# A change to a kernel

A Trainium2 kernel in raw Bass. Each change is traced through the code before it is run; then its result is given, and at the end why.

## The inputs

The reference program's inputs, by name, type and shape:

~~~text
r_bottom_mlp_out: float32 [2048, 128]
ids: int32 [2048, 27]
tbl_0: float32 [1000, 128]
tbl_1: float32 [12500, 128]
tbl_2: float32 [1000, 128]
tbl_3: float32 [1000, 128]
tbl_4: float32 [125000, 128]
tbl_5: float32 [1000, 128]
tbl_6: float32 [1250, 128]
tbl_7: float32 [1250, 128]
tbl_8: float32 [1000, 128]
tbl_9: float32 [1250, 128]
tbl_10: float32 [1000, 128]
tbl_11: float32 [12500, 128]
tbl_12: float32 [1000, 128]
tbl_13: float32 [12500, 128]
tbl_14: float32 [1000, 128]
tbl_15: float32 [1250, 128]
tbl_16: float32 [1250, 128]
tbl_17: float32 [1000, 128]
tbl_18: float32 [1000, 128]
tbl_19: float32 [12500, 128]
tbl_20: float32 [1250, 128]
tbl_21: float32 [1250, 128]
tbl_22: float32 [1250, 128]
tbl_23: float32 [12500, 128]
tbl_24: float32 [1000, 128]
tbl_25: float32 [1250, 128]
tbl_26: float32 [1000, 128]
W_top1: float32 [607, 512]
b_top1: float32 [512]
W_top2: float32 [512, 256]
b_top2: float32 [256]
W_top3: float32 [256, 1]
~~~

## The kernel

This version passes the check below.

~~~python
import concourse.bass as bass
from concourse import mybir
from contextlib import ExitStack
BATCH, FEATURES, D = 2048, 27, 128
SMALL_VOCAB = 1000
ONEHOT_TABLES = 8
BLOCK, HALF, TILE = 512, 256, 128
TILES = BLOCK // TILE
HEAD, FULL = -1, BATCH // BLOCK - 1
LAST = FULL
BLOCKS = FULL + 2
PAD = 32
GROUP = 4
JG = BLOCK // GROUP
PG = FEATURES - 1
PAIRS = FEATURES * PG // 2
CHUNK = PAIRS // 3
H1, H2 = 512, 256
HIGH, LOW = 0, 1
def at_block(i, b):
    return isinstance(i, int) and i == b
def half_width(i):
    return at_block(i, HEAD) or at_block(i, LAST)
def before(i, per_block):
    return 0 if at_block(i, HEAD) else i * per_block + per_block // 2
def groups(i):
    return JG // 2 if half_width(i) else JG
def items(i):
    return GROUP * groups(i)
def slots(vocabs):
    onehot = [f for f in range(FEATURES) if vocabs[f] == SMALL_VOCAB][:ONEHOT_TABLES]
    gathered = [f for f in range(FEATURES) if f not in onehot]
    return gathered, onehot
def pair_rows(order):
    rows = []
    for f in range(1, FEATURES):
        for g in range(f):
            a, b = max(order[f], order[g]), min(order[f], order[g])
            rows.append(D + a * (a - 1) // 2 + b)
    return rows
def dlrm_tower(nc, bottom, ids, ids_onehot, tables, w_bottom_a, w_pairs, w_bottom_b, b1, w2, b2, w3, out):
    fp32, fp32r, i32 = mybir.dt.float32, mybir.dt.float32r, mybir.dt.int32
    ALU = mybir.AluOpType
    ACT = mybir.ActivationFunctionType
    gathered, onehot = slots([t.shape[0] for t in tables])
    NG, NO = len(gathered), len(onehot)
    VB = 8
    VP = SMALL_VOCAB // VB
    VP_A = VP // 16 * 16
    FQ = 4
    TQ = (NG + FQ - 1) // FQ
    RAWS = 5
    OP = NO // 2
    assert NO % 2 == 0 and VP <= 128
    def hot_use(half, p, bank):
        return [(("hot", half, p), bank)]
    def tile_use(t, first_bank):
        return [(("tile", t, u), (first_bank + u) % 2) for u in range(TQ)]
    first, inner = tile_use(2, 0)[:2], [(use, (1 - b)) for use, b in tile_use(2, 0)[2:]]
    build_plan = (hot_use(0, 0, 0) + hot_use(0, 1, 1) + tile_use(0, 0) + hot_use(0, 2, 1) + hot_use(0, 3, 0)
                  + tile_use(1, 1) + first
                  + inner[0:1] + hot_use(1, 0, 0) + inner[1:2] + hot_use(1, 1, 1) + inner[2:3] + hot_use(1, 2, 0)
                  + hot_use(1, 3, 1) + tile_use(3, 0))
    LATE_PAIRS = range(1, OP)
    tile0 = [(("tile", 0, u), 1) for u in range(TQ)]
    tile0[3] = (tile0[3][0], 0)
    last_plan = (tile0[0:2] + hot_use(0, 0, 0) + tile0[2:] + hot_use(0, 1, 0) + hot_use(0, 2, 1) + hot_use(0, 3, 0)
                 + tile_use(1, 1))
    BUILDS = len(build_plan)
    assert OP == 4 and TQ == 5
    def plan(i):
        return last_plan if at_block(i, LAST) else build_plan
    def bank_slots(u):
        return range(u * FQ, min((u + 1) * FQ, NG))
    def nth(i, *use):
        return [u for u, _ in plan(i)].index(use)
    def bank_of(i, s):
        return plan(i)[s][1]
    def tile_end(i, t):
        return nth(i, "tile", t, TQ - 1) + 1
    def hot_end(i, half, p):
        return nth(i, "hot", half, p) + 1
    HOTS = 2 * 2 * NO
    GB = 8
    GU = TILE // GROUP // GB
    GRAMS = TILES * GU
    GC = GROUP * PG
    GR = (GROUP - 1) * PAD + PG
    RB = 4
    RG = (PG + RB - 1) // RB
    M1, M2 = H1 // 128, H2 // 128
    USE_R, USE_G, USE_X = 0, 1, 1 + RG
    USE_1 = USE_X + 3
    USE_2 = USE_1 + M1
    USE_Y = USE_2 + M2
    DENSE = USE_Y + 1
    reader = ["dve"] + ["dve" if u % 2 == 0 else "act" for u in range(RG)] + ["dve"] * 3 + ["dve"] * M1 + ["act"] * M2 + ["act"]
    HIGHS = 1 + 3 + M1
    assert DENSE % 2 == 0 and len(reader) == DENSE
    def read_by(engine, upto):
        return reader[:upto].count(engine)
    ctx = ExitStack()
    with ctx:
        def sb(name, shape, dt):
            return ctx.enter_context(nc.sbuf_tensor(name, shape, dt))
        def sem(name):
            return ctx.enter_context(nc.semaphore(name))
        KIB = 1024
        arena_at = (nc.sbuf_base + 31) // 32 * 32
        arena = sb("arena", [128, 20 * KIB // 4], fp32)
        weight_arena_at = (nc.sbuf_base + 31) // 32 * 32
        weight_arena = sb("weight_arena", [128, 12 * KIB // 4], fp32)
        def in_arena(name, shape, dt, at):
            return nc.alloc_sbuf_tensor_at(name, shape, dt, offset=arena_at + at)
        def in_weight_arena(name, shape, dt, at):
            return nc.alloc_sbuf_tensor_at(name, shape, dt, offset=weight_arena_at + at)
        raw = in_arena("raw", [128, RAWS, VB * D], fp32, 0)
        w1p_raw = in_weight_arena("w1p_raw", [CHUNK, 3, H1], fp32, 0)
        w1b_raw = in_weight_arena("w1b_raw", [128, H1], fp32, 6 * KIB)
        w2_raw = in_weight_arena("w2_raw", [128, M1, H2], fp32, 8 * KIB)
        pairT = in_weight_arena("pairT", [CHUNK, 2, 3, BLOCK], fp32r, 0)
        gram = in_arena("gram", [GR, PG, JG], fp32, 0)
        h1 = in_arena("h1", [128, 2, M1, BLOCK], fp32r, 0)
        h2 = in_arena("h2", [128, M2, BLOCK], fp32, 16 * KIB)
        embT = sb("embT", [128, HALF, PAD], fp32)
        rows = sb("rows", [128, 2, NG * D], fp32)
        idx = sb("idx", [128, TILES, FEATURES], i32)
        table_at = (nc.sbuf_base + 31) // 32 * 32
        table = sb("table", [128, NO, 2, VB * D], fp32r)
        late_rows = nc.alloc_sbuf_tensor_at("late_rows", [128, 2, NO - 2, D], fp32,
                                            offset=table_at + 2 * 2 * VB * D * 4)
        assert 2 * (NO - 2) * D <= 2 * VB * D
        id_raw = sb("id_raw", [128, 2, 2, HALF], i32)
        hot = sb("hot", [128, 2, 2, VB // 2, HALF], fp32r)
        vocab_i = sb("vocab_i", [128, VB], i32)
        vocab = sb("vocab", [128, VB], fp32)
        ident = sb("ident", [128, 128], fp32)
        packed = sb("packed", [128, GROUP, PAIRS], fp32)
        w1b_more = packed[:, 0:2, 0:H1 // 2]
        bot = sb("bot", [128, GROUP, D], fp32)
        botT = sb("botT", [128, 2, BLOCK], fp32r)
        w1p = sb("w1p", [CHUNK, 2, 3, H1], fp32r)
        w1b = sb("w1b", [128, 2, H1], fp32r)
        w2s = sb("w2s", [128, 2, M1, H2], fp32r)
        w3s = sb("w3s", [128, M2], fp32)
        b1s = sb("b1s", [128, M1], fp32)
        b2s = sb("b2s", [128, M2], fp32)
        y = sb("y", [1, BLOCK], fp32)
        ps_build = [ctx.enter_context(nc.psum_tensor(f"ps_build{i}", [128, 512], fp32)) for i in range(2)]
        ps_gram = [ctx.enter_context(nc.psum_tensor(f"ps_gram{i}", [128, 1024], fp32)) for i in range(2)]
        ps_dense = [ctx.enter_context(nc.psum_tensor(f"ps_dense{i}", [128, 512], fp32)) for i in range(2)]
        consts_made = sem("consts_made")
        weights_in = sem("weights_in")
        idx_in = [sem(f"idx_in{t}") for t in range(TILES)]
        rows_in = [[sem(f"rows_in{s}_{u}") for u in range(TQ)] for s in range(2)]
        late_in = [sem(f"late_in{p}") for p in range(OP)]
        raw_in = [sem(f"raw_in{s}") for s in range(RAWS)]
        id_in = [sem(f"id_in{s}") for s in range(2)]
        bot_in = sem("bot_in")
        pad_set = sem("pad_set")
        table_high = sem("table_high")
        table_low = sem("table_low")
        w1b_added = sem("w1b_added")
        weights_high = sem("weights_high")
        weights_low = sem("weights_low")
        loads_begun = sem("loads_begun")
        gathers_begun = sem("gathers_begun")
        hot_made = sem("hot_made")
        hot_used = sem("hot_used")
        built = sem("built")
        emb_done = sem("emb_done")
        grammed = sem("grammed")
        gram_dve = sem("gram_dve")
        gram_act = sem("gram_act")
        densed = sem("densed")
        relu_done = sem("relu_done")
        high_made = sem("high_made")
        dense_dve = sem("dense_dve")
        dense_act = sem("dense_act")
        dve_step = sem("dve_step")
        out_done = sem("out_done")
        dense_read = {"dve": dense_dve, "act": dense_act}
        WEIGHT_LOADS = 7
        FIRST_STEPS = [(0, (0, 1), 0), (1, (0,), 1), (1, (1,), 2), (2, (0,), 3), (2, (1,), 4), (3, (0, 1), None)]
        def second_steps(i, half):
            more = half == 0 and not half_width(i)
            return [(u, (0, 1), u - 1 if more and u in (1, 2) else None) for u in range(GU)]
        def gram_pieces(t, u, k):
            rows_k = slice(PAD * k, min(PAD * (k + 1), GR))
            src = ps_gram[u % 2][rows_k, :].rearrange("p (h c) -> p h c", h=2)
            src = src[:, :, 0:GB // 2 * GC].rearrange("p h (g c) -> p c h g", g=GB // 2)[:, k * PG:(k + 1) * PG]
            j = (t * GU + u) * GB
            dst = gram[rows_k, :, j:j + GB].rearrange("p f (h g) -> p f h g", h=2)
            return dst, src
        all_banks = ps_dense + [b[:, h * 512:(h + 1) * 512] for b in ps_gram for h in (0, 1)] + ps_build
        def dense_ring(i):
            return all_banks if at_block(i, LAST) else ps_dense
        def dense_at(i, w):
            return dense_ring(i)[w % len(dense_ring(i))]
        def pack_pieces(i, u):
            J = groups(i)
            for n in range(u * RB, min((u + 1) * RB, PG)):
                f = n + 1
                at = f * (f - 1) // 2
                src = dense_at(i, USE_G + u)[0:J, (n % RB) * 128:(n % RB + 1) * 128]
                yield packed[0:J, :, at:at + f], src.rearrange("p (k g) -> p k g", k=GROUP)[:, :, 0:f]
        block = ctx.enter_context(nc.Block())
        @block.sync
        def _(sp):
            def load_idx(at, t):
                sp.dma_start(idx[:, t, :], ids[bass.ds(at + t * TILE, TILE), :]).then_inc(idx_in[t], 16)
            def load_ids(at, n):
                half, p = n // OP, n % OP
                src = ids_onehot[2 * p:2 * p + 2, bass.ds(at + half * HALF, HALF)]
                sp.dma_start(id_raw[:, n % 2, :, :], src.unsqueeze(0).broadcast_to([128, 2, HALF])).then_inc(id_in[n % 2], 16)
            def load_bottom(i, at):
                src = bottom[bass.ds(at, items(i)), :].rearrange("(j k) d -> j k d", k=GROUP)
                sp.dma_start(bot[0:groups(i), :, :], src).then_inc(bot_in, 16)
            def load_table(q):
                src = tables[onehot[q]].rearrange("(p v) d -> p (v d)", v=VB)
                sp.dma_start(raw[0:VP_A, q % RAWS, :], src[0:VP_A, :]).then_inc(raw_in[q % RAWS], 16)
                sp.dma_start(raw[VP_A:VP, q % RAWS, :], src[VP_A:VP, :]).then_inc(raw_in[q % RAWS], 16)
            def store(i, at):
                sp.wait_ge(dense_act, read_by("act", DENSE) * (i + 2))
                sp.sem_inc(loads_begun, 1)
                sp.dma_start(out[bass.ds(at, items(i)), :].rearrange("b o -> o b"), y[:, 0:items(i)]).then_inc(out_done, 16)
            def next_idx(i, at, t):
                for u in range(TQ):
                    sp.wait_ge(rows_in[t % 2][u], 16 * len(bank_slots(u)) * (2 * i + t // 2))
                    sp.sem_inc(loads_begun, 1)
                load_idx(at, t)
            def next_ids(i, at, n):
                sp.wait_ge(hot_made, before(i, HOTS) + 4 * (n - 1))
                sp.sem_inc(loads_begun, 1)
                load_ids(at, n)
            def next_bottom(i, at):
                sp.wait_ge(densed, DENSE * i + USE_R + 1)
                sp.sem_inc(loads_begun, 1)
                load_bottom(i, at)
            load_idx(0, 0)
            load_ids(0, 0)
            load_table(0)
            load_table(1)
            load_ids(0, 1)
            load_table(2)
            load_table(3)
            load_idx(0, 1)
            load_table(4)
            load_idx(HALF, 2)
            load_idx(HALF, 3)
            for q in range(RAWS, NO):
                sp.wait_ge(table_low, q - RAWS + 1)
                load_table(q)
            load_bottom(HEAD, 0)
            for n in range(2, OP):
                next_ids(HEAD, 0, n)
            for t in range(2):
                for u in range(TQ):
                    sp.wait_ge(rows_in[t][u], 16 * len(bank_slots(u)))
                load_idx(HALF, t)
                next_ids(0, HALF, t)
            next_bottom(0, HALF)
            for n in range(2, OP + 1):
                next_ids(0, HALF, n)
            store(HEAD, 0)
            for n in range(OP + 1, 2 * OP):
                next_ids(0, HALF, n)
            with sp.Fori(1, FULL) as i:
                at = sp.snap(i * BLOCK + HALF)
                at_before = sp.snap(i * BLOCK - HALF)
                next_idx(i, at, 0)
                next_idx(i, at, 1)
                next_idx(i, at, 2)
                next_ids(i, at, 0)
                next_ids(i, at, 1)
                next_idx(i, at, 3)
                next_bottom(i, at)
                for n in range(2, OP + 1):
                    next_ids(i, at, n)
                store(i - 1, at_before)
                for n in range(OP + 1, 2 * OP):
                    next_ids(i, at, n)
            last = BATCH - HALF
            next_idx(LAST, last, 0)
            next_idx(LAST, last, 1)
            next_ids(LAST, last, 0)
            next_bottom(LAST, last)
            store(LAST - 1, last - BLOCK)
            store(LAST, last)
            sp.wait_ge(out_done, 16 * BLOCKS)
        @block.gpsimd
        def _(pool):
            nc.gpsimd.iota(vocab_i[:, :], pattern=[[1, VB]], base=0, channel_multiplier=VB).then_inc(consts_made, 1)
            nc.gpsimd.memset(ident[:, :], 0.0).then_inc(consts_made, 1)
            pool.wait_ge(consts_made, 2)
            nc.gpsimd.affine_select(out=ident[:, :], in_=ident[:, :], compare_op=ALU.not_equal, fill=1.0, base=0,
                                    pattern=[[-1, 128]], channel_multiplier=1).then_inc(consts_made, 1)
            def gather(i, t):
                pool.wait_ge(idx_in[t], 16 * (i + (2 if t < 2 else 1)))
                for u in range(TQ):
                    if t >= 2:
                        pool.wait_ge(built, before(i, BUILDS) + nth(i, "tile", t - 2, u) + 1)
                    elif at_block(i, 0):
                        pool.wait_ge(built, nth(HEAD, "tile", t, u) + 1)
                    elif not at_block(i, HEAD):
                        pool.wait_ge(built, before(i - 1, BUILDS) + nth(i - 1, "tile", t + 2, u) + 1)
                    pool.sem_inc(gathers_begun, 1)
                    for s in bank_slots(u):
                        f = gathered[s]
                        nc.gpsimd.indirect_dma_start(
                            rows[:, t % 2, s * D:(s + 1) * D], None, tables[f],
                            bass.IndirectOffsetOnAxis(idx[:, t, f:f + 1], 0)).then_inc(rows_in[t % 2][u], 16)
            for t in range(2):
                gather(HEAD, t)
            for t in range(TILES):
                gather(0, t)
            with pool.Fori(1, FULL) as i:
                for t in range(TILES):
                    gather(i, t)
            gather(LAST, 0)
            pool.wait_ge(idx_in[1], 16 * (LAST + 2))
            pool.wait_ge(built, before(LAST - 1, BUILDS) + hot_end(LAST - 1, 1, 1))
            for p in LATE_PAIRS:
                for t in range(2):
                    for q in (2 * p, 2 * p + 1):
                        f = onehot[q]
                        nc.gpsimd.indirect_dma_start(
                            late_rows[:, t, q - 2, :], None, tables[f],
                            bass.IndirectOffsetOnAxis(idx[:, t, f:f + 1], 0)).then_inc(late_in[p], 16)
            gather(LAST, 1)
        @block.vector
        def _(dve):
            def low_part(dst, whole, high):
                return nc.vector.tensor_tensor(dst, whole, high.bitcast(fp32), ALU.subtract)
            def split_table(q):
                dve.wait_ge(table_high, q + 1)
                low_part(table[0:VP, q, LOW, :], raw[0:VP, q % RAWS, :], table[0:VP, q, HIGH, :]).then_inc(table_low, 1)
            def make_hot(i, half, p, parts=range(4)):
                n = half * OP + p
                if 0 in parts:
                    dve.wait_ge(id_in[n % 2], 16 * (before(i, OP) + n // 2 + 1))
                for part in parts:
                    q, v0 = part // 2, part % 2
                    if part < 3:
                        if not (at_block(i, HEAD) and n == 0):
                            dve.wait_ge(hot_used, 3 * (before(i, 2 * OP) + n - 1) + part + 1)
                    elif n > 0:
                        dve.wait_ge(built, before(i, BUILDS) + hot_end(i, (n - 1) // OP, (n - 1) % OP))
                    elif at_block(i, 0):
                        dve.wait_ge(built, hot_end(HEAD, 0, OP - 1))
                    elif not at_block(i, HEAD):
                        dve.wait_ge(built, before(i - 1, BUILDS) + hot_end(i - 1, 1, OP - 1))
                    for v in range(VB // 2):
                        row = v0 * VB // 2 + v
                        last = nc.vector.tensor_scalar(hot[0:VP, q, v0, v, :], id_raw[0:VP, n % 2, q, :],
                                                       vocab[0:VP, row:row + 1], None, ALU.is_equal)
                    last.then_inc(hot_made, 1)
            def empty_gram(i, t, u):
                dve.wait_ge(grammed, before(i, GRAMS) + t * GU + u + 1)
                for k in (0, 1):
                    last = nc.vector.tensor_copy(*gram_pieces(t, u, k))
                last.then_inc(gram_dve, 1)
            def pairs_of_half(i, half, next_hot):
                for n in range(2 * GU):
                    empty_gram(i, 2 * half + n // GU, n % GU)
                    if next_hot and n % 2:
                        make_hot(*next_hot, [n // 2])
            def dense_low(i, w, high_n, dst, high, rows_used=128):
                dve.wait_ge(high_made, HIGHS * (i + 1) + high_n + 1)
                low_part(dst, dense_at(i, w)[0:rows_used, 0:items(i)], high).then_inc(dense_dve, 1)
            def pack(i, u):
                dve.wait_ge(densed, DENSE * (i + 1) + USE_G + u + 1)
                for dst, src in pack_pieces(i, u):
                    last = nc.vector.tensor_copy(dst, src)
                last.then_inc(dense_dve, 1)
            def dense(i, hots):
                for u in range(0, RG, 2):
                    pack(i, u)
                    hots(1, u // 2)
                for c in range(3):
                    dense_low(i, USE_X + c, 1 + c, pairT[:, LOW, c, 0:items(i)], pairT[:, HIGH, c, 0:items(i)], CHUNK)
                hots(2, 0)
                for m in range(M1):
                    if m < 3:
                        hots(2, m + 1)
                    dense_low(i, USE_1 + m, 4 + m, h1[:, LOW, m, 0:items(i)], h1[:, HIGH, m, 0:items(i)])
            def add_w1b():
                dve.wait_ge(weights_in, 16 * WEIGHT_LOADS)
                halves = w1b_raw[:, :].rearrange("p (a b) -> p a b", a=2)
                nc.vector.tensor_tensor(halves, halves, w1b_more, ALU.add).then_inc(w1b_added, 1)
            def split_weights():
                dve.wait_ge(weights_high, 3)
                low_part(w1p[:, LOW, :, :], w1p_raw[:, :, :], w1p[:, HIGH, :, :]).then_inc(weights_low, 1)
                low_part(w1b[:, LOW, :], w1b_raw[:, :], w1b[:, HIGH, :]).then_inc(weights_low, 1)
                low_part(w2s[:, LOW, :, :], w2_raw[:, :, :], w2s[:, HIGH, :, :]).then_inc(weights_low, 1)
            def bottom_low(i):
                dense_low(i, USE_R, 0, botT[:, LOW, 0:items(i)], botT[:, HIGH, 0:items(i)])
            def first_half(i, next_hot):
                if at_block(i, LAST):
                    dense(i - 1, lambda p, part: None)
                else:
                    dense(i - 1, lambda p, part: make_hot(i, 0, p, [part]))
                    make_hot(i, 0, 3)
                pairs_of_half(i, 0, next_hot)
            def second_half(i):
                for p in range(1, OP):
                    make_hot(i, 1, p)
                bottom_low(i)
                pairs_of_half(i, 1, (i + 1, 0, 0))
            nc.vector.memset(embT[:, :, FEATURES:PAD], 0.0).then_inc(pad_set, 1)
            dve.wait_ge(consts_made, 1)
            nc.vector.tensor_copy(vocab[:, :], vocab_i[:, :]).then_inc(dve_step, 1)
            dve.wait_ge(dve_step, 1)
            make_hot(HEAD, 0, 0)
            split_table(0)
            split_table(1)
            for p in range(1, OP):
                make_hot(HEAD, 0, p, [0])
                split_table(2 * p)
                make_hot(HEAD, 0, p, [1])
                split_table(2 * p + 1)
                make_hot(HEAD, 0, p, [2, 3])
            add_w1b()
            pairs_of_half(HEAD, 0, (0, 0, 0))
            split_weights()
            bottom_low(HEAD)
            first_half(0, (0, 1, 0))
            second_half(0)
            with dve.Fori(1, FULL) as i:
                first_half(i, (i, 1, 0))
                second_half(i)
            first_half(LAST, None)
            bottom_low(LAST)
            dense(LAST, lambda p, part: None)
        @block.scalar
        def _(act):
            def load_weights():
                for dst, src in ((w1b_raw[:, :], w_bottom_a), (w1b_more, w_bottom_b.rearrange("p (a b) -> p a b", a=2)),
                                 (w1p_raw[:, :, :], w_pairs.rearrange("(c p) h -> p c h", c=3)),
                                 (w2_raw[:, :, :], w2.rearrange("(c p) h -> p c h", p=128)),
                                 (w3s[:, :], w3), (b1s[:, :], b1), (b2s[:, :], b2)):
                    act.dma_start(dst, src).then_inc(weights_in, 16)
            def split_table(q):
                act.wait_ge(raw_in[q % RAWS], 32 * (q // RAWS + 1))
                nc.scalar.copy(table[0:VP, q, HIGH, :], raw[0:VP, q % RAWS, :]).then_inc(table_high, 1)
            def split_weights():
                act.wait_ge(weights_in, 16 * WEIGHT_LOADS)
                nc.scalar.copy(w1p[:, HIGH, :, :], w1p_raw[:, :, :]).then_inc(weights_high, 1)
                nc.scalar.copy(w2s[:, HIGH, :, :], w2_raw[:, :, :]).then_inc(weights_high, 1)
                act.wait_ge(w1b_added, 1)
                nc.scalar.copy(w1b[:, HIGH, :], w1b_raw[:, :]).then_inc(weights_high, 1)
            def emb_hot(i, half, p):
                s = nth(i, "hot", half, p)
                act.wait_ge(built, before(i, BUILDS) + s + 1)
                nc.scalar.copy(embT[:, :, NG + 2 * p:NG + 2 * p + 2],
                               ps_build[bank_of(i, s)][:, :].rearrange("p (q b) -> p b q", q=2)).then_inc(emb_done, 1)
            def emb_tile(i, t, banks=range(TQ)):
                for u in banks:
                    s = nth(i, "tile", t, u)
                    n = min(FQ, NG - u * FQ)
                    act.wait_ge(built, before(i, BUILDS) + s + 1)
                    src = ps_build[bank_of(i, s)][:, 0:n * 128].rearrange("p (f b) -> p b f", f=n)
                    b = t % 2 * TILE
                    nc.scalar.copy(embT[:, b:b + TILE, u * FQ:u * FQ + n], src).then_inc(emb_done, 1)
            def empty_gram(i, t, u):
                act.wait_ge(grammed, before(i, GRAMS) + t * GU + u + 1)
                for k in (2, 3):
                    last = nc.scalar.copy(*gram_pieces(t, u, k))
                last.then_inc(gram_act, 1)
            def pairs_of_half(i, half, dense=None):
                t = 2 * half
                for u, banks, lookups in FIRST_STEPS:
                    if 1 in banks:
                        empty_gram(i, t, u)
                    if lookups is not None:
                        emb_tile(i, t + 1, [lookups])
                    if u == 0 and dense is not None:
                        layer3(dense)
                for u, banks, lookups in second_steps(i, half):
                    empty_gram(i, t + 1, u)
                    if lookups is not None:
                        emb_tile(i, t + 2, [lookups])
            def dense_high(i, w, dst, rows_used=128):
                act.wait_ge(densed, DENSE * (i + 1) + w + 1)
                nc.scalar.copy(dst, dense_at(i, w)[0:rows_used, 0:items(i)]).then_inc(high_made, 1)
            def bottom_high(i):
                dense_high(i, USE_R, botT[:, HIGH, 0:items(i)])
            def relayout(i, banks=range(RG)):
                for u in banks:
                    if reader[USE_G + u] == "act":
                        act.wait_ge(densed, DENSE * (i + 1) + USE_G + u + 1)
                        for dst, src in pack_pieces(i, u):
                            last = nc.scalar.copy(dst, src)
                        last.then_inc(dense_act, 1)
            def pair_highs(i, chunks=range(3)):
                for c in chunks:
                    dense_high(i, USE_X + c, pairT[:, HIGH, c, 0:items(i)], CHUNK)
            def layer1(i, between=lambda m: None):
                for m in range(M1):
                    between(m)
                    w = USE_1 + m
                    act.wait_ge(densed, DENSE * (i + 1) + w + 1)
                    bank = dense_at(i, w)[:, 0:items(i)]
                    nc.scalar.activation(bank, bank, ACT.Relu,
                                         bias=b1s[:, m:m + 1]).then_inc(relu_done, 1)
                    act.wait_ge(relu_done, M1 * (i + 1) + m + 1)
                    nc.scalar.copy(h1[:, HIGH, m, 0:items(i)], bank).then_inc(high_made, 1)
            def layer2(i, m):
                w = USE_2 + m
                act.wait_ge(densed, DENSE * (i + 1) + w + 1)
                nc.scalar.activation(h2[:, m, 0:items(i)], dense_at(i, w)[:, 0:items(i)], ACT.Relu,
                                     bias=b2s[:, m:m + 1]).then_inc(dense_act, 1)
            def layer3(i):
                act.wait_ge(densed, DENSE * (i + 1) + USE_Y + 1)
                if not at_block(i, HEAD):
                    act.wait_ge(out_done, 16 * (i + 1))
                nc.scalar.copy(y[:, 0:items(i)].rearrange("p (j k) -> p k j", k=GROUP),
                               dense_at(i, USE_Y)[0:1, 0:items(i)].rearrange("p (k j) -> p k j", k=GROUP)).then_inc(dense_act, 1)
            def second_half(i):
                for p in range(OP - 1):
                    emb_tile(i, 2, [p + 2])
                    emb_hot(i, 1, p)
                emb_hot(i, 1, OP - 1)
                bottom_high(i)
                pairs_of_half(i, 1)
            def first_half(i):
                relayout(i - 1)
                emb_hot(i, 0, 0)
                pair_highs(i - 1)
                emb_hot(i, 0, 1)
                layer1(i - 1, lambda m: emb_tile(i, 0, [m]))
                emb_tile(i, 0, [4])
                layer2(i - 1, 0)
                emb_hot(i, 0, 2)
                emb_hot(i, 0, 3)
                layer2(i - 1, 1)
                pairs_of_half(i, 0, i - 1)
            def last_half():
                relayout(LAST - 1, [0])
                emb_tile(LAST, 0, [0])
                relayout(LAST - 1, [1, 2, 3, 4])
                emb_tile(LAST, 0, [1])
                relayout(LAST - 1, [5, 6])
                emb_hot(LAST, 0, 0)
                pair_highs(LAST - 1, [0, 1])
                emb_tile(LAST, 0, [2])
                pair_highs(LAST - 1, [2])
                emb_tile(LAST, 0, [3, 4])
                layer1(LAST - 1, lambda m: emb_hot(LAST, 0, m) if m else None)
                layer2(LAST - 1, 0)
                layer2(LAST - 1, 1)
                pairs_of_half(LAST, 0, LAST - 1)
            for q in range(NO):
                split_table(q)
                if q == 3:
                    emb_hot(HEAD, 0, 0)
                if q == 5:
                    load_weights()
                    emb_hot(HEAD, 0, 1)
            emb_tile(HEAD, 0)
            emb_hot(HEAD, 0, 2)
            emb_hot(HEAD, 0, 3)
            pairs_of_half(HEAD, 0)
            split_weights()
            bottom_high(HEAD)
            first_half(0)
            second_half(0)
            with act.Fori(1, FULL) as i:
                first_half(i)
                second_half(i)
            last_half()
            bottom_high(LAST)
            relayout(LAST)
            pair_highs(LAST)
            layer1(LAST)
            layer2(LAST, 0)
            layer2(LAST, 1)
            layer3(LAST)
        @block.tensor
        def _(pe):
            def build_bank(i, s):
                def uses(b, upto):
                    return [n for n in range(upto) if bank_of(b, n) == bank_of(i, s)]
                if uses(i, s):
                    pe.wait_ge(emb_done, before(i, BUILDS) + uses(i, s)[-1] + 1)
                elif at_block(i, 0):
                    pe.wait_ge(emb_done, uses(HEAD, BUILDS // 2)[-1] + 1)
                elif not at_block(i, HEAD):
                    pe.wait_ge(emb_done, before(i - 1, BUILDS) + uses(i - 1, BUILDS)[-1] + 1)
                return ps_build[bank_of(i, s)]
            def dense_bank(i, w):
                past = w - len(dense_ring(i))
                if past >= 0:
                    pe.wait_ge(dense_read[reader[past]],
                               read_by(reader[past], DENSE) * (i + 1) + read_by(reader[past], past + 1))
                return dense_at(i, w)
            def onehot_pair(i, half, p, parts=range(4)):
                n = half * OP + p
                s = nth(i, "hot", half, p)
                bank = build_bank(i, s) if 0 in parts else ps_build[bank_of(i, s)]
                for part in parts:
                    q, v0 = part // 2, part % 2
                    if at_block(i, HEAD) and v0 == 0:
                        pe.wait_ge(table_low, 2 * p + q + 1)
                    pe.wait_ge(hot_made, before(i, HOTS) + 4 * n + part + 1)
                    for v in range(VB // 2):
                        row = (v0 * VB // 2 + v) * D
                        for bits in (HIGH, LOW):
                            last = nc.tensor.matmul(bank[:, q * HALF:(q + 1) * HALF],
                                                    table[0:VP, 2 * p + q, bits, row:row + D],
                                                    hot[0:VP, q, v0, v, :], start=(v0 == v == bits == 0),
                                                    stop=(v0 == 1 and v == VB // 2 - 1 and bits == LOW))
                    last.then_inc(hot_used if part < 3 else built, 1)
            def transpose_tile(i, t, banks=range(TQ)):
                for u in banks:
                    pe.wait_ge(rows_in[t % 2][u], 16 * len(bank_slots(u)) * (before(i, 2) + t // 2 + 1))
                    bank = build_bank(i, nth(i, "tile", t, u))
                    for f, s in enumerate(bank_slots(u)):
                        last = nc.tensor.transpose(bank[:, f * 128:(f + 1) * 128], rows[:, t % 2, s * D:(s + 1) * D],
                                                   ident[:, :])
                    last.then_inc(built, 1)
            def transpose_late(p):
                pe.wait_ge(late_in[p], 16 * 4)
                bank = build_bank(LAST, nth(LAST, "hot", 0, p))
                for q in range(2):
                    for t in range(2):
                        c = q * HALF + t * TILE
                        last = nc.tensor.transpose(bank[:, c:c + TILE], late_rows[:, t, 2 * p + q - 2, :], ident[:, :])
                last.then_inc(built, 1)
            def pair_products(i, t, u, banks):
                v = t * GU + u
                if 0 in banks:
                    if u == 0:
                        pe.wait_ge(emb_done, before(i, BUILDS) + max(tile_end(i, t), hot_end(i, t // 2, OP - 1)))
                    if v >= 2:
                        pe.wait_ge(gram_dve, before(i, GRAMS) + v - 1)
                        pe.wait_ge(gram_act, before(i, GRAMS) + v - 1)
                for b in banks:
                    for g in range(GB // 2):
                        at = t % 2 * TILE + (u * GB + b * GB // 2 + g) * GROUP
                        c = b * 512 + g * GC
                        last = nc.tensor.matmul(ps_gram[u % 2][0:GR, c:c + GC],
                                                embT[:, at:at + GROUP, :].rearrange("p k g -> p (k g)")[:, 0:GR],
                                                embT[:, at:at + GROUP, 1:FEATURES], start=True, stop=True)
                if 1 in banks:
                    last.then_inc(grammed, 1)
            def bottom_back(i):
                pe.wait_ge(bot_in, 16 * (i + 2))
                if not at_block(i, HEAD):
                    pe.wait_ge(dense_act, read_by("act", DENSE) * (i + 1))
                J = groups(i)
                for k in range(GROUP):
                    last = nc.tensor.transpose(dense_at(i, USE_R)[:, k * J:(k + 1) * J], bot[0:J, k, :], ident[0:J, 0:J])
                last.then_inc(densed, 1)
            def relayout(i, banks):
                J = groups(i)
                if 0 in banks:
                    pe.wait_ge(gram_dve, before(i, GRAMS) + J // GB)
                    pe.wait_ge(gram_act, before(i, GRAMS) + J // GB)
                for u in banks:
                    bank = dense_bank(i, USE_G + u)
                    for n in range(u * RB, min((u + 1) * RB, PG)):
                        last = nc.tensor.transpose(bank[0:J, (n % RB) * 128:(n % RB) * 128 + GR], gram[0:GR, n, 0:J],
                                                   ident[0:GR, 0:GR])
                    last.then_inc(densed, 1)
            def wait_dense(i, upto):
                for e in ("dve", "act"):
                    pe.wait_ge(dense_read[e], read_by(e, DENSE) * (i + 1) + read_by(e, upto))
            def pairs_back(i, chunks):
                J = groups(i)
                if 0 in chunks:
                    wait_dense(i, USE_X)
                for c in chunks:
                    bank = dense_bank(i, USE_X + c)
                    for k in range(GROUP):
                        last = nc.tensor.transpose(bank[0:CHUNK, k * J:(k + 1) * J],
                                                   packed[0:J, k, c * CHUNK:(c + 1) * CHUNK], ident[0:J, 0:J])
                    last.then_inc(densed, 1)
            def split_product(bank, w, x, first=False, end=False):
                for m, (a, b) in enumerate(((HIGH, HIGH), (HIGH, LOW), (LOW, HIGH))):
                    last = nc.tensor.matmul(bank, w(a), x(b), start=(first and m == 0), stop=(end and m == 2))
                return last
            def layer1(i, between=lambda m: None):
                for m in range(M1):
                    between(m)
                    bank = dense_bank(i, USE_1 + m)
                    cols = slice(m * 128, (m + 1) * 128)
                    if m == 0:
                        wait_dense(i, USE_G)
                    if m == 0 and at_block(i, HEAD):
                        pe.wait_ge(weights_low, 3)
                    bank = bank[:, 0:items(i)]
                    split_product(bank, lambda a: w1b[:, a, cols], lambda b: botT[:, b, 0:items(i)], first=True)
                    if m == 0:
                        wait_dense(i, USE_1)
                    for c in range(3):
                        last = split_product(bank, lambda a: w1p[:, a, c, cols], lambda b: pairT[:, b, c, 0:items(i)],
                                             end=(c == 2))
                    last.then_inc(densed, 1)
            def layer2(i, m, chunks=range(M1)):
                w = USE_2 + m
                bank = dense_bank(i, w) if 0 in chunks else dense_at(i, w)
                cols = slice(m * 128, (m + 1) * 128)
                for c in chunks:
                    if m == 0:
                        wait_dense(i, USE_1 + c + 1)
                    last = split_product(bank[:, 0:items(i)], lambda a: w2s[:, a, c, cols], lambda b: h1[:, b, c, 0:items(i)],
                                         first=(c == 0), end=(c == M1 - 1))
                if M1 - 1 in chunks:
                    last.then_inc(densed, 1)
            def layer3(i):
                bank = dense_bank(i, USE_Y)
                for c in range(M2):
                    wait_dense(i, USE_2 + c + 1)
                    last = nc.tensor.matmul(bank[0:1, 0:items(i)], w3s[:, c:c + 1], h2[:, c, 0:items(i)],
                                            start=(c == 0), stop=(c == M2 - 1))
                last.then_inc(densed, 1)
            def pairs_of_half(i, half, dense=None):
                t = 2 * half
                for u, banks, lookups in FIRST_STEPS:
                    pair_products(i, t, u, banks)
                    if lookups is not None:
                        transpose_tile(i, t + 1, [lookups])
                    if u == 0 and dense is not None:
                        layer3(dense)
                for u, banks, lookups in second_steps(i, half):
                    pair_products(i, t + 1, u, banks)
                    if lookups is not None:
                        transpose_tile(i, t + 2, [lookups])
            def second_half(i):
                for p in range(OP - 1):
                    onehot_pair(i, 1, p, [0, 1])
                    transpose_tile(i, 2, [p + 2])
                    onehot_pair(i, 1, p, [2, 3])
                onehot_pair(i, 1, OP - 1)
                bottom_back(i)
                pairs_of_half(i, 1)
            def first_half(i):
                onehot_pair(i, 0, 0, [0])
                relayout(i - 1, [0])
                onehot_pair(i, 0, 0, [1])
                relayout(i - 1, [1, 2])
                onehot_pair(i, 0, 0, [2])
                relayout(i - 1, [3, 4])
                onehot_pair(i, 0, 0, [3])
                relayout(i - 1, [5, 6])
                onehot_pair(i, 0, 1, [0])
                pairs_back(i - 1, [0, 1])
                onehot_pair(i, 0, 1, [1])
                pairs_back(i - 1, [2])
                onehot_pair(i, 0, 1, [2, 3])
                layer1(i - 1, lambda m: transpose_tile(i, 0, [m]))
                layer2(i - 1, 0, [0, 1, 2])
                transpose_tile(i, 0, [4])
                layer2(i - 1, 0, [3])
                onehot_pair(i, 0, 2)
                onehot_pair(i, 0, 3)
                layer2(i - 1, 1)
                pairs_of_half(i, 0, i - 1)
            def last_half():
                onehot_pair(LAST, 0, 0, [0])
                relayout(LAST - 1, [0])
                transpose_tile(LAST, 0, [0])
                relayout(LAST - 1, [1, 2])
                onehot_pair(LAST, 0, 0, [1])
                relayout(LAST - 1, [3, 4])
                onehot_pair(LAST, 0, 0, [2])
                transpose_tile(LAST, 0, [1])
                relayout(LAST - 1, [5, 6])
                onehot_pair(LAST, 0, 0, [3])
                pairs_back(LAST - 1, [0, 1])
                transpose_tile(LAST, 0, [2])
                pairs_back(LAST - 1, [2])
                transpose_tile(LAST, 0, [3, 4])
                layer1(LAST - 1, lambda m: transpose_late(m) if m else None)
                layer2(LAST - 1, 0)
                layer2(LAST - 1, 1)
                pairs_of_half(LAST, 0, LAST - 1)
            pe.wait_ge(consts_made, 3)
            onehot_pair(HEAD, 0, 0)
            onehot_pair(HEAD, 0, 1)
            transpose_tile(HEAD, 0)
            onehot_pair(HEAD, 0, 2)
            onehot_pair(HEAD, 0, 3)
            pe.wait_ge(pad_set, 1)
            pairs_of_half(HEAD, 0)
            bottom_back(HEAD)
            first_half(0)
            second_half(0)
            with pe.Fori(1, FULL) as i:
                first_half(i)
                second_half(i)
            last_half()
            bottom_back(LAST)
            relayout(LAST, range(RG))
            pairs_back(LAST, range(3))
            layer1(LAST)
            layer2(LAST, 0)
            layer2(LAST, 1)
            layer3(LAST)
def kernel(**inputs):
    import numpy as _np
    import concourse.bacc as _bacc
    from concourse import mybir as _mybir
    from concourse.bass_utils import run_bass_kernel_spmd as _run
    nc = _bacc.Bacc("TRN2", target_bir_lowering=False, num_devices=1)
    tables = [_np.asarray(inputs[f"tbl_{f}"]) for f in range(FEATURES)]
    ids = _np.asarray(inputs["ids"])
    w1 = _np.asarray(inputs["W_top1"])
    gathered, onehot = slots([t.shape[0] for t in tables])
    layouts = {
        "bottom": _np.asarray(inputs["r_bottom_mlp_out"]),
        "ids": ids,
        "ids_onehot": ids[:, onehot].T,
        "w_bottom_a": w1[0:D],
        "w_pairs": w1[pair_rows(gathered + onehot)],
        "w_bottom_b": w1[D + PAIRS:],
        "b1": _np.asarray(inputs["b_top1"]).reshape(H1 // 128, 128).T,
        "w2": _np.asarray(inputs["W_top2"]),
        "b2": _np.asarray(inputs["b_top2"]).reshape(H2 // 128, 128).T,
        "w3": _np.asarray(inputs["W_top3"]).reshape(H2 // 128, 128).T,
    }
    arrays, args = {}, {}
    def operand(name, a):
        a = _np.ascontiguousarray(a)
        arrays[name + "_dram"] = a
        return nc.dram_tensor(name + "_dram", a.shape, _mybir.dt.from_np(a.dtype), kind="ExternalInput").ap()
    for name, a in layouts.items():
        args[name] = operand(name, a)
    args["tables"] = [operand(f"tbl_{f}", t) for f, t in enumerate(tables)]
    args["out"] = nc.dram_tensor("y_dram", (BATCH, 1), _mybir.dt.float32, kind="ExternalOutput").ap()
    dlrm_tower(nc, **args)
    r = _run(nc, [arrays], core_ids=[0])
    return r.results[0]["y_dram"]
~~~

## The check

Each version is built for the chip and then run in the instruction-level simulator with its race detector on. The run must end, and the outputs must be finite and agree with the reference within bounds. A version can fail by a data race, a semaphore race, a deadlock, NaN or inf, wrong values, a read of memory that it has not written, or a refusal by the build. The simulator fills memory that was never written with NaN and refuses most reads of bytes that still belong to an earlier tile.

## Change 1, to the kernel above

~~~diff
--- before.py
+++ after.py
@@ -360,9 +360,10 @@
                 for k in (0, 1):
                     last = nc.vector.tensor_copy(*gram_pieces(t, u, k))
                 last.then_inc(gram_dve, 1)
-            def pairs_of_half(i, half, next_hot):
+            def pairs_of_half(i, half, next_hot, between=lambda n: None):
                 for n in range(2 * GU):
                     empty_gram(i, 2 * half + n // GU, n % GU)
+                    between(n)
                     if next_hot and n % 2:
                         make_hot(*next_hot, [n // 2])
             def dense_low(i, w, high_n, dst, high, rows_used=128):
@@ -383,16 +384,28 @@
                 for m in range(M1):
                     if m < 3:
                         hots(2, m + 1)
-                    dense_low(i, USE_1 + m, 4 + m, h1[:, LOW, m, 0:items(i)], h1[:, HIGH, m, 0:items(i)])
+                    def wide(a):
+                        return a[:, 0:items(i)].rearrange("p (a b) -> p a b", b=HALF)
+                    whole = packed[:, 0:items(i) // HALF, 0:HALF]
+                    dve.wait_ge(densed, DENSE * (i + 1) + USE_1 + m + 1)
+                    nc.vector.tensor_scalar(whole, wide(dense_at(i, USE_1 + m)), b1s[:, m:m + 1],
+                                            0.0, ALU.add, ALU.max).then_inc(relu_done, 1)
+                    dve.wait_ge(relu_done, M1 * (i + 1) + m + 1)
+                    dve.wait_ge(high_made, HIGHS * (i + 1) + 4 + m + 1)
+                    low_part(wide(h1[:, LOW, m, :]), whole, wide(h1[:, HIGH, m, :])).then_inc(dense_dve, 1)
             def add_w1b():
                 dve.wait_ge(weights_in, 16 * WEIGHT_LOADS)
                 halves = w1b_raw[:, :].rearrange("p (a b) -> p a b", a=2)
                 nc.vector.tensor_tensor(halves, halves, w1b_more, ALU.add).then_inc(w1b_added, 1)
-            def split_weights():
-                dve.wait_ge(weights_high, 3)
-                low_part(w1p[:, LOW, :, :], w1p_raw[:, :, :], w1p[:, HIGH, :, :]).then_inc(weights_low, 1)
-                low_part(w1b[:, LOW, :], w1b_raw[:, :], w1b[:, HIGH, :]).then_inc(weights_low, 1)
-                low_part(w2s[:, LOW, :, :], w2_raw[:, :, :], w2s[:, HIGH, :, :]).then_inc(weights_low, 1)
+            def split_weights(n):
+                if n in (2, 4, 6):
+                    dve.wait_ge(weights_high, n // 2)
+                if n == 2:
+                    low_part(w1p[:, LOW, :, :], w1p_raw[:, :, :], w1p[:, HIGH, :, :]).then_inc(weights_low, 1)
+                if n == 4:
+                    low_part(w1b[:, LOW, :], w1b_raw[:, :], w1b[:, HIGH, :]).then_inc(weights_low, 1)
+                if n == 6:
+                    low_part(w2s[:, LOW, :, :], w2_raw[:, :, :], w2s[:, HIGH, :, :]).then_inc(weights_low, 1)
             def bottom_low(i):
                 dense_low(i, USE_R, 0, botT[:, LOW, 0:items(i)], botT[:, HIGH, 0:items(i)])
             def first_half(i, next_hot):
@@ -421,8 +434,7 @@
                 split_table(2 * p + 1)
                 make_hot(HEAD, 0, p, [2, 3])
             add_w1b()
-            pairs_of_half(HEAD, 0, (0, 0, 0))
-            split_weights()
+            pairs_of_half(HEAD, 0, (0, 0, 0), split_weights)
             bottom_low(HEAD)
             first_half(0, (0, 1, 0))
             second_half(0)
@@ -443,12 +455,15 @@
             def split_table(q):
                 act.wait_ge(raw_in[q % RAWS], 32 * (q // RAWS + 1))
                 nc.scalar.copy(table[0:VP, q, HIGH, :], raw[0:VP, q % RAWS, :]).then_inc(table_high, 1)
-            def split_weights():
-                act.wait_ge(weights_in, 16 * WEIGHT_LOADS)
-                nc.scalar.copy(w1p[:, HIGH, :, :], w1p_raw[:, :, :]).then_inc(weights_high, 1)
-                nc.scalar.copy(w2s[:, HIGH, :, :], w2_raw[:, :, :]).then_inc(weights_high, 1)
-                act.wait_ge(w1b_added, 1)
-                nc.scalar.copy(w1b[:, HIGH, :], w1b_raw[:, :]).then_inc(weights_high, 1)
+            def split_weights(n):
+                if n == 1:
+                    act.wait_ge(weights_in, 16 * WEIGHT_LOADS)
+                    nc.scalar.copy(w1p[:, HIGH, :, :], w1p_raw[:, :, :]).then_inc(weights_high, 1)
+                if n == 3:
+                    act.wait_ge(w1b_added, 1)
+                    nc.scalar.copy(w1b[:, HIGH, :], w1b_raw[:, :]).then_inc(weights_high, 1)
+                if n == 5:
+                    nc.scalar.copy(w2s[:, HIGH, :, :], w2_raw[:, :, :]).then_inc(weights_high, 1)
             def emb_hot(i, half, p):
                 s = nth(i, "hot", half, p)
                 act.wait_ge(built, before(i, BUILDS) + s + 1)
@@ -467,7 +482,7 @@
                 for k in (2, 3):
                     last = nc.scalar.copy(*gram_pieces(t, u, k))
                 last.then_inc(gram_act, 1)
-            def pairs_of_half(i, half, dense=None):
+            def pairs_of_half(i, half, dense=None, between=lambda n: None):
                 t = 2 * half
                 for u, banks, lookups in FIRST_STEPS:
                     if 1 in banks:
@@ -476,10 +491,13 @@
                         emb_tile(i, t + 1, [lookups])
                     if u == 0 and dense is not None:
                         layer3(dense)
+                    if 1 in banks:
+                        between(u)
                 for u, banks, lookups in second_steps(i, half):
                     empty_gram(i, t + 1, u)
                     if lookups is not None:
                         emb_tile(i, t + 2, [lookups])
+                    between(GU + u)
             def dense_high(i, w, dst, rows_used=128):
                 act.wait_ge(densed, DENSE * (i + 1) + w + 1)
                 nc.scalar.copy(dst, dense_at(i, w)[0:rows_used, 0:items(i)]).then_inc(high_made, 1)
@@ -500,11 +518,8 @@
                     between(m)
                     w = USE_1 + m
                     act.wait_ge(densed, DENSE * (i + 1) + w + 1)
-                    bank = dense_at(i, w)[:, 0:items(i)]
-                    nc.scalar.activation(bank, bank, ACT.Relu,
-                                         bias=b1s[:, m:m + 1]).then_inc(relu_done, 1)
-                    act.wait_ge(relu_done, M1 * (i + 1) + m + 1)
-                    nc.scalar.copy(h1[:, HIGH, m, 0:items(i)], bank).then_inc(high_made, 1)
+                    nc.scalar.activation(h1[:, HIGH, m, 0:items(i)], dense_at(i, w)[:, 0:items(i)], ACT.Relu,
+                                         bias=b1s[:, m:m + 1]).then_inc(high_made, 1)
             def layer2(i, m):
                 w = USE_2 + m
                 act.wait_ge(densed, DENSE * (i + 1) + w + 1)
@@ -560,8 +575,7 @@
             emb_tile(HEAD, 0)
             emb_hot(HEAD, 0, 2)
             emb_hot(HEAD, 0, 3)
-            pairs_of_half(HEAD, 0)
-            split_weights()
+            pairs_of_half(HEAD, 0, None, split_weights)
             bottom_high(HEAD)
             first_half(0)
             second_half(0)
~~~

### Trace

1. The diff, hunk by hunk.
   - DVE `pairs_of_half` gains `between(n)`, called after each `empty_gram`.
   - DVE `dense`, layer 1: `tensor_scalar` now reads the dense PSUM bank and `b1s`, writes `packed[:, 0:items//HALF, 0:HALF]` and increments `relu_done`. `low_part` then reads `packed` and h1 HIGH, writes h1 LOW and increments `dense_dve`.
   - DVE `split_weights(n)` acts at n = 2, 4, 6. The standalone call is gone.
   - ACT `split_weights(n)` acts at n = 1, 3, 5, with w1b now before w2.
   - ACT `pairs_of_half` calls `between(u)` when bank 1 is in the step, then `between(GU + u)`.
   - ACT `layer1` becomes one Relu from PSUM to h1 HIGH, incrementing `high_made`. The in-place PSUM write and the `relu_done` wait are removed.

2. Weight split counts. GU = 128/4/8 = 4. FIRST_STEPS contain bank 1 for u = 0, 1, 2, 3 once each, so ACT calls between(0..3). `second_steps(HEAD, 0)` gives between(4..7). ACT increments `weights_high` to 1 (w1p), 2 (w1b), 3 (w2). DVE waits for 1, 2, 3 at n = 2, 4, 6 and reads w1p, w1b, w2. The orders match, and `weights_low` reaches 3 as `pe.wait_ge(weights_low, 3)` needs.

3. Can this deadlock? ACT at n=1 waits for `weights_in` 16*7, whose DMAs ACT itself issued at q == 5. ACT at n=3 waits for `w1b_added`, incremented by `add_w1b()` before DVE enters `pairs_of_half`. DVE at n=2 needs ACT past n=1, which only needs `grammed` for steps 0 and 1. PE needs `gram_dve` and `gram_act` at v-1 for product v, so product 2 needs each engine past step 0. DVE gives `gram_dve` for step 2 before its wait. Every wait points backwards, so there is no cycle.

4. Weight arena. Does pairT (12 KiB at 0) overwrite a raw weight still being read? `pair_highs(HEAD)` waits for USE_X in `densed`. PE's `pairs_back` first does `wait_dense(i, USE_X)`, covering DVE's pack increments, which follow all three DVE splits in program order. `weights_high` orders DVE after ACT's reads. The arena is safe.

5. `b1s` on DVE: who orders its load before the first read? `add_w1b` contains `dve.wait_ge(weights_in, 16 * WEIGHT_LOADS)`, the full count of seven DMAs, so the bytes have landed.

6. Shapes. items = 256 in HEAD and LAST gives [128,1,256]. Items = 512 gives [128,2,256]. `packed` is [128,4,351], so both views fit. `wide(h1[:, LOW, m, :])` cuts to items first. One PSUM input, an fp32 [P,1] scalar, an immediate 0.0 and an SBUF output are legal for DVE.

7. `packed` as scratch: can PE still be transposing from it? DVE waits for `densed` at USE_1+m+1. PE issued `pairs_back` before layer 1, and matmuls complete in program order, so those reads are over. ACT's odd-u packs were covered by PE's `wait_dense(i, USE_X)`.
   The next block's ACT pack waits for a relayout that PE reaches only after `layer2`, whose `wait_dense(i, USE_1 + c + 1)` includes every `low_part`. That closes reuse across blocks.

8. Reuse across m: `tensor_scalar` m+1 writes `packed` after `low_part` m read it, both on DVE. VectorE's queue is FIFO and the next op starts after the previous pipe empties, so the write follows the read. The read-after-write uses a real wait, `dve.wait_ge(relu_done, M1 * (i + 1) + m + 1)`. In HEAD that is 1, 2, 3, 4. For i = 0 it is 5..8. In LAST = 3 it is 17..20. Only DVE increments it now, so the counts agree.

9. Values. ACT writes relu(x+b1) into fp32r HIGH. DVE computes max(x+b1, 0) in fp32 and subtracts HIGH. The sum restores the activation, so no numerical error is expected.

10. Bank release to PE. For w = USE_1+2 in a two-bank ring, `dense_bank` waits for `dense_dve` covering USE_1+0. That increment follows `high_made` for the same m, so ACT's read is complete as well. PE does not overwrite either reader.

11. Now the two readers of one bank. ACT in `layer1`: `act.wait_ge(densed, DENSE * (i + 1) + w + 1)`, then `activation(h1 HIGH, dense_at(i, w)...)`. DVE: `dve.wait_ge(densed, DENSE * (i + 1) + USE_1 + m + 1)`, then `tensor_scalar(whole, wide(dense_at(i, USE_1 + m)), ...)`. The same PE increment opens both, on the same bank, all 128 partitions.
    Does anything order them? The `high_made` wait stands after `tensor_scalar`, before `low_part`. ACT does not wait for `relu_done`. DVE's wait for `high_made` at m-1 says nothing about m.

12. Concrete case, i = HEAD, m = 0. USE_1 = 1+7+3 = 11, DENSE = 19. Both engines wait for `densed` 12. w = 11 selects `ps_dense[1]`. Both then stream columns 0..255 of that bank in all four quadrants. At m = 1 both take `ps_dense[0]` at `densed` 13. A middle block, i = 1, repeats this with 38+12 = 50 and 512 columns.
    LAST uses its eight-bank ring: 11 % 8 = 3, again one bank for both.

13. Is a pair of reads harmful? In PSUM, per the Trainium skill's page "PSUM — Partial Sum Buffer", ScalarE and VectorE accessing one bank and quadrant at once raise `PSUM_COLLISION`, read against read included, and readers mostly get wrong data. The old order was closed by `dense_low` waiting for `high_made` before touching the bank.

14. Do other places share this? `gram_pieces` gives DVE k = 0, 1 (partitions 0-63) and ACT k = 2, 3 (64-121), separate quadrants. `pack` gives each bank to one reader. `bottom_low` and the pair lows still wait for `high_made`. The new `tensor_scalar` is the only unordered sharing.

15. Weighing. The weight interleave, scratch reuse and counts close. What remains is the unordered ACT and DVE access to one PSUM bank in layer 1, opened by one semaphore value in every block. The residual doubt is whether the detector counts two reads as a conflict. The forecast is a PSUM bank conflict, first met in layer 1 of block HEAD.

Verdict before the run: it fails with a data race (chance of passing: 37 in 100).

### Result

The version failed with a data race.

~~~text
PsumBankConflict: PSUM bank conflict (core 0): Activation READ(ps_dense1) and the earlier DVE READ(ps_dense1) both use PSUM bank 7, partitions 0-31, and nothing orders them: the earlier instruction is DVE instruction #153 and engine Activation is only synchronized with DVE instructions through #144.
Prior Instruction I-1478 : DVE TensorScalarPtr wait:S[densed]>=12 out=[dt.float32@packed_set:[[1404, 128], [1, 256]]] in=[dt.float32@ps_dense1_set:[[512, 128], [1, 256]], dt.float32@b1s_set:[[4, 128], [1, 1]], 0] op0=AluOpType.add reverse0=False op1=AluOpType.max reverse1=False apply_transpose=False is_tensor_scalar_addr=False is_scalar_tensor_tensor=False is_tensor_tensor_scan=False negate_second_output=False  update:S[relu_done]++1
Current Instruction I-2368 : ACT Activation wait:S[densed]>=12 out=[dt.float32r@h1_55_set:[[4096, 128], [1, 256]]] in=[dt.float32@ps_dense1_set:[[512, 128], [1, 256]], dt.float32@b1s_set:[[4, 128], [1, 1]], 1, 0] func=ActivationFunctionType.Relu  update:S[high_made]++1
~~~

## Trying a fix

Steps 11 and 12 found it: DVE #153, the `tensor_scalar`, and ACT's `Relu` both read `ps_dense1`, bank 7, after only `densed>=12`. The `high_made` wait for m must stand before the DVE read, as `dense_low` has it; `reader` already names DVE the last reader.

~~~diff
--- before.py
+++ after.py
@@ -389,8 +389,8 @@
                     whole = packed[:, 0:items(i) // HALF, 0:HALF]
                     dve.wait_ge(densed, DENSE * (i + 1) + USE_1 + m + 1)
+                    dve.wait_ge(high_made, HIGHS * (i + 1) + 4 + m + 1)
                     nc.vector.tensor_scalar(whole, wide(dense_at(i, USE_1 + m)), b1s[:, m:m + 1],
                                             0.0, ALU.add, ALU.max).then_inc(relu_done, 1)
                     dve.wait_ge(relu_done, M1 * (i + 1) + m + 1)
-                    dve.wait_ge(high_made, HIGHS * (i + 1) + 4 + m + 1)
                     low_part(wide(h1[:, LOW, m, :]), whole, wide(h1[:, HIGH, m, :])).then_inc(dense_dve, 1)
             def add_w1b():
~~~

In HEAD, m = 0, DVE now waits for `high_made` 5, ACT's completed `Relu`; later blocks use the same formula. ACT needs no `relu_done`, so no cycle arises. PE reuses a bank only after `dense_dve`, which follows both reads. The remaining risk is a fault the first one hid: `packed` is rewritten for m + 1 after `low_part` m with no wait, resting on VectorE's FIFO. That risk looks small. Chance of passing: 88 in 100.

The patched version failed with a data race.

~~~text
RaceCondition: Single-core race (core 0)
WRITE(packed) without proper synchronization with prior op READ(packed) which is DVE instruction #154, but this WRITE is only synchronized with DVE instructions through #153.
Prior Instruction I-1481 : DVE TensorTensor wait:S[relu_done]>=1 out=[dt.float32r@h1_55_set+2048:[[4096, 128], [1, 256]]] in=[dt.float32@packed_set:[[1404, 128], [1, 256]], dt.float32@h1_55_set:[[4096, 128], [1, 256]]] op=AluOpType.subtract  update:S[dense_dve]++1
[cut]
~~~

### A second try, on top of the first

The bank fault no longer shows, so the first patch held; it exposed a fault the forecast wrongly left to VectorE's FIFO, and step 8 with it. DVE #154 is `low_part` for HEAD, m = 0, opened by `relu_done>=1` and reading `packed`. The cut message leaves out the later WRITE; it is likely the `tensor_scalar` for m = 1. DVE is synchronized with itself only through #153, by the `relu_done` wait; `densed` and `high_made` for m = 1 do not need `low_part` 0. The single `whole` scratch set this off. A repair needs a completion wait on `low_part` m - 1. It already increments `dense_dve`, so no semaphore is needed. `read_by("dve", USE_1 + m)` counts the block's DVE uses before m: 8 + m. The next block's packs are already ordered through PE's `layer2`.

~~~diff
--- before.py
+++ after.py
@@ -390,4 +390,5 @@
                     dve.wait_ge(densed, DENSE * (i + 1) + USE_1 + m + 1)
                     dve.wait_ge(high_made, HIGHS * (i + 1) + 4 + m + 1)
+                    dve.wait_ge(dense_dve, read_by("dve", DENSE) * (i + 1) + read_by("dve", USE_1 + m))
                     nc.vector.tensor_scalar(whole, wide(dense_at(i, USE_1 + m)), b1s[:, m:m + 1],
                                             0.0, ALU.add, ALU.max).then_inc(relu_done, 1)
~~~

`dense_dve` counts 12 per block: one bottom, four packs, three pair lows and four layer-1 lows. In HEAD the waits are 8, 9, 10 and 11, each reached by DVE's own earlier instructions, so they cannot deadlock. Each m > 0 covers the prior read of `packed`. The new risk is a wrong count, which the fixed DVE order makes unlikely. A further hidden race in the weight split or across blocks is the main doubt; PE's waits appear to cover both. Chance of passing: 89 in 100.

The patched version passed the check.

The run confirms that both reported orderings are supplied; the patched version was not run on a chip. The patch cures both faults, and the `dense_dve` wait at m = 0 adds nothing, since PE's `wait_dense(i, USE_1)` already covers it. It gives up the overlap of DVE's `tensor_scalar` with ACT's Relu on one bank.

"must stand before the DVE read" in the first try is too strong: an ACT wait on `relu_done` before its Relu would also order the pair. The second try's naming of the later WRITE, and of its engine, was a guess at left-out lines; the passing run bears it out, since the only line added is a wait on DVE before that `tensor_scalar`. "A repair needs a completion wait on `low_part` m - 1" is too strong as well: two scratch areas used in turn, with a wait on `low_part` m - 2, would also order the reuse.

## Why change 1 failed

Per the Trainium skill's PSUM page, two engines may not access one bank and quadrant unordered, reads included. Before the change `dense_low` waited for `high_made` ahead of its bank read.

The runs showed a second rule. The check counts a VectorE write to SBUF after a read of the same bytes by an earlier VectorE instruction as a race unless a wait or an explicit drain covers that read. Queue order did not count here. That the later write is VectorE's is inferred from the patch that passed, since the message is cut. Before the change layer 1 used no scratch in `packed`, so nothing there needed such a wait.

A chip would be harmed by the first fault whenever the reads overlap: that page measured `PSUM_COLLISION` for a ScalarE read with a VectorE read, with mostly wrong data for the readers. Not run here. For the second fault the runs show only that the check refuses it, not that a chip would give wrong values.

The trace in hindsight. The forecast was right, decided by steps 11 and 12.

Step 12 is false in "DENSE = 19": USE_2 = 15, USE_Y = 17, DENSE = 18. Its "38+12 = 50" for i = 1 is therefore 36 + 12 = 48. HEAD is untouched, since the factor i + 1 is 0.

Step 3 is false in "which only needs `grammed` for steps 0 and 1": before `between(1)` ACT also runs `emb_tile` for banks 0, 1 and 2 of tile 1, each behind a wait on `built`. PE issues those transposes before product 2, so no cycle follows.

Step 8 is false in "the next op starts after the previous pipe empties": the Trainium skill's VectorE page says an op that is not held starts earlier. Its conclusion on reuse of `packed` across m did not satisfy the check, which reported a race there once the bank fault was gone. Step 15 is therefore false in saying that "scratch reuse" closes, and in leaving the bank sharing as all that remains.

The first result settles the doubt in step 15: the checker does count two reads of one bank. That run did not clear the weight interleave; the patched version keeps it and passes.

To carry over. When a change lets a second engine read the same quadrant of a PSUM bank directly, check that a wait on the completion of whichever read is to come first stands before the other read, not only before the instruction that combines the results. A shared wait on the producer does not order the two readers. When it also reuses one scratch buffer in a loop, check that a completion wait or an explicit drain covers the last read before the next write, even on one engine.
